# A change to a kernel

A Trainium2 kernel in Tile for eight cores. Each change is traced through the code before it is run; then its result is given, and at the end why.

## The inputs

From the reference program:

~~~python
kernel_name = 'mk_xattn_ffn_d1_seqx_r8_83caf0'
~~~

The reference program's inputs, by name, type and shape, before any split over the cores:

~~~text
x: bfloat16 [32, 64, 512]
ctx_4096: bfloat16 [32, 64, 512]
L0_xattn_Wq: bfloat16 [512, 64]
L0_xattn_Wk: bfloat16 [512, 64]
L0_xattn_Wv: bfloat16 [512, 64]
L0_xattn_Wo: bfloat16 [64, 512]
L0_xattn_bo: bfloat16 [64]
L0_xattn_g: bfloat16 [1, 64, 1]
L0_ffn_U_top: bfloat16 [512, 64]
L0_ffn_S_top: bfloat16 [64]
L0_ffn_Vh_top: bfloat16 [64, 512]
L0_ffn_U_tail: bfloat16 [512, 448]
L0_ffn_S_tail: bfloat16 [448]
L0_ffn_Vh_tail: bfloat16 [448, 512]
L0_ffn_U_tail_r: bfloat16 [512, 4]
L0_ffn_S_tail_r: bfloat16 [4]
L0_ffn_Vh_tail_r: bfloat16 [4, 512]
L0_ffn_alpha: bfloat16 [64]
L0_ffn_beta: bfloat16 [64]
L0_ffn_D: bfloat16 [4]
L0_ffn_R: bfloat16 [4, 4]
L0_ffn_bias: bfloat16 [512]
~~~

## The kernel

This version passes the check below.

~~~python
import concourse.bass as bass
import concourse.tile as tile
from concourse import mybir
from concourse.libnrt import PhysicalAddress
from concourse.replica_groups import get_dma_mask_from_physical, logical_to_physical_core_id
BF = mybir.dt.bfloat16
F32 = mybir.dt.float32
AF = mybir.ActivationFunctionType
ALU = mybir.AluOpType
AX = mybir.AxisListType
ET = mybir.EngineType
ALL = ("core_a", "core_b", "hbm")
def input_shard_spec():
    return {
        "x": (ALL, None, None),
        "ctx_4096": (ALL, None, None),
        "L0_ffn_U_top": (ALL, None),
        "L0_ffn_U_tail": (ALL, None),
        "L0_ffn_U_tail_r": (ALL, None),
    }
def kernel(tc: tile.TileContext, ins: dict, outs: list) -> None:
    nc = tc.nc
    out = outs[0]
    I = {k.replace("L0_xattn_", "").replace("L0_ffn_", ""): v for k, v in ins.items()}
    with (
        nc.allow_low_precision("bf16 intermediates"),
        nc.allow_non_contiguous_dma("small parameter vectors"),
        tc.tile_pool(name="per", bufs=1) as per,
        tc.tile_pool(name="wk", bufs=2) as wkp,
        tc.tile_pool(name="lg", bufs=2, space=bass.MemoryType.PSUM) as lgp,
        tc.tile_pool(name="acc", bufs=2, space=bass.MemoryType.PSUM) as accp,
        tc.tile_pool(name="atp", bufs=1, space=bass.MemoryType.PSUM) as atp,
        tc.tile_pool(name="smp", bufs=1, space=bass.MemoryType.PSUM) as smp,
        tc.manual_schedule(),
    ):
        def T(name, shape, dt=BF):
            return per.tile(shape, dt, name=name)
        def acc(dt=F32, n=512):
            return accp.tile([128, n], dt, name="acc" if dt == F32 else "accb", tag="acc")
        V_, S_, G_, A_, P_ = nc.vector, nc.sync, nc.gpsimd, nc.scalar, nc.tensor
        ctx = [T(f"ctx{P}", [128, 512]) for P in range(2)]
        xin = [T(f"xin{P}", [128, 512]) for P in range(2)]
        wk, wq, wv = (T(n, [128, 4, 64]) for n in ("wk", "wq", "wv"))
        wo = T("wo", [64, 512])
        V = T("V", [128, 4, 512])
        U = T("U", [64, 512])
        Vr = T("Vr", [4, 512])
        Rm = T("Rm", [4, 4])
        sS = T("sS", [128, 4])
        sab = T("sab", [64, 2])
        sr = T("sr", [4, 2])
        g_bc = T("g_bc", [128, 64])
        bo_r = T("bo_r", [1, 64])
        bias_bc = T("bias_bc", [128, 512])
        def pair(t, P):
            return t[2 * P:2 * P + 2, :, :].rearrange("b c n -> (b c) n")
        def rows(w):
            return w[:, :].rearrange("(j p) c -> p j c", p=128)
        ident = T("ident", [128, 128])
        sel2 = T("sel2", [128, 2])
        ones = T("ones", [128, 1])
        one_r = T("one_r", [1, 128])
        c512 = T("c512", [128, 128])
        mhalf = T("mhalf", [128, 8], F32)
        wobd = T("wobd", [128, 4, 2, 64])
        Gbd = T("Gbd", [128, 8, 128])
        warm = T("warm", [128, 512])
        UrT = T("UrT", [4, 64])
        sums = smp.tile([128, 512], F32, name="sums")
        V_.memset(warm[:], 0.0)
        V_.memset(ones[:], 1.0)
        V_.memset(one_r[:], 1.0)
        V_.memset(sel2[:], 0.0)
        V_.memset(sel2[0:64, 0:1], 1.0)
        V_.memset(sel2[64:128, 1:2], 1.0)
        V_.memset(mhalf[:], -0.5)
        V_.memset(c512[:], 1.0 / 512)
        V_.memset(wobd[:], 0.0)
        V_.memset(Gbd[:], 0.0)
        G_.memset(ident[:], 0.0)
        G_.affine_select(out=ident[:], in_=ident[:], compare_op=ALU.not_equal, fill=1.0, base=0, pattern=[[-1, 128]], channel_multiplier=1)
        S_.dma_start(out=wk[:], in_=rows(I["Wk"]))
        A_.dma_start(out=ctx[0][:], in_=pair(I["ctx_4096"], 0))
        S_.dma_start(out=xin[0][:], in_=pair(I["x"], 0))
        A_.dma_start(out=wq[:], in_=rows(I["Wq"]))
        S_.dma_start(out=xin[1][:], in_=pair(I["x"], 1))
        A_.dma_start(out=wo[:], in_=I["Wo"][:, :])
        S_.dma_start(out=wv[:], in_=rows(I["Wv"]))
        A_.dma_start(out=ctx[1][:], in_=pair(I["ctx_4096"], 1))
        G_.dma_start(out=sS[0:64, 0:1], in_=I["S_top"][:].unsqueeze(1))
        G_.dma_start(out=sab[:, 0:1], in_=I["alpha"][:].unsqueeze(1))
        G_.dma_start(out=sab[:, 1:2], in_=I["beta"][:].unsqueeze(1))
        G_.dma_start(out=sS[64:128, 0:1], in_=I["S_tail"][0:64].unsqueeze(1))
        G_.dma_start(out=sS[:, 1:4], in_=I["S_tail"][64:448].rearrange("(j p) -> p j", p=128))
        S_.dma_start(out=U[:, 0:64], in_=I["U_top"][:, :])
        S_.dma_start(out=U[:, 64:512], in_=I["U_tail"][:, :])
        S_.dma_start(out=V[:, 1:4, :], in_=I["Vh_tail"][64:448, :].rearrange("(j p) n -> p j n", p=128))
        S_.dma_start(out=V[0:64, 0, :], in_=I["Vh_top"][:, :])
        S_.dma_start(out=V[64:128, 0, :], in_=I["Vh_tail"][0:64, :])
        S_.dma_start(out=sr[:, 0:1], in_=I["S_tail_r"][:].unsqueeze(1))
        S_.dma_start(out=sr[:, 1:2], in_=I["D"][:].unsqueeze(1))
        S_.dma_start(out=Rm[:], in_=I["R"][:, :])
        S_.dma_start(out=UrT[:], in_=I["U_tail_r"][:, :].rearrange("o r -> r o"))
        S_.dma_start(out=Vr[:], in_=I["Vh_tail_r"][:, :])
        S_.dma_start(out=bo_r[:], in_=I["bo"][:].unsqueeze(0))
        S_.dma_start(out=g_bc[:], in_=I["g"][0, :, 0].partition_broadcast(128))
        S_.dma_start(out=bias_bc[:], in_=I["bias"][:].partition_broadcast(128))
        xn = [T(f"xn{P}", [128, 512]) for P in range(2)]
        xc = [T(f"xc{P}", [128, 512]) for P in range(2)]
        xb = [T(f"xb{P}", [128, 512]) for P in range(2)]
        mv = T("mv", [128, 2, 2], F32)
        vpe = T("vpe", [128, 2], F32)
        rstd1 = T("rstd1", [128, 2], F32)
        def ln1_stats(P):
            st = wkp.tile([128, 6], F32, name="st")
            V_.bn_stats(out=st[:], in_=xin[P][:])
            V_.bn_aggr(out=mv[:, P, :], in_=st[:])
            V_.tensor_scalar(vpe[:, P:P + 1], mv[:, P, 1:2], 1e-5, None, op0=ALU.add)
            G_.tensor_tensor(rstd1[:, P:P + 1], vpe[:, P:P + 1], mhalf[:, 0:1], op=ALU.pow)
        def ln1_apply(P):
            V_.tensor_scalar(xn[P][:], xin[P][:], mv[:, P, 0:1], rstd1[:, P:P + 1], op0=ALU.subtract, op1=ALU.mult)
        def x_side(P):
            G_.tensor_scalar(xc[P][:], xin[P][:], mv[:, P, 0:1], None, op0=ALU.subtract)
            G_.tensor_tensor(xb[P][:], xin[P][:], bias_bc[:], op=ALU.add)
        def transpose_dup(w, name):
            ps = acc(BF)
            for j in range(4):
                for d in range(2):
                    P_.transpose(ps[64 * d:64 * d + 64, j * 128:(j + 1) * 128], w[:, j, :], ident[:])
            t = T(name, [128, 512])
            V_.tensor_copy(t[:], ps[:])
            return t
        def transpose4(src, name):
            ps = acc(BF)
            for c in range(4):
                P_.transpose(ps[:, c * 128:(c + 1) * 128], src[:, c * 128:(c + 1) * 128], ident[:])
            t = T(name, [128, 512])
            V_.tensor_copy(t[:], ps[:])
            return t
        lgt = {}
        et = {}
        def logits(tile_id):
            kind, P, i = tile_id
            ps = lgp.tile([128, 2, 512], F32, name="lg", tag="lg")
            for b in range(2):
                r = slice(64 * b, 64 * b + 64)
                if kind == "k":
                    P_.matmul(ps[:, b, :], lhsT=ctx[P][r, i * 128:(i + 1) * 128], rhs=wkT[r, :], start=True, stop=True)
                else:
                    P_.matmul(ps[:, b, :], lhsT=wqT[r, i * 128:(i + 1) * 128], rhs=xn[P][r, :], start=True, stop=True)
            lgt[tile_id] = ps
        def expo(tile_id):
            kind, P, i = tile_id
            t = T(f"e{kind}{P}{i}", [128, 2, 512])
            A_.activation(t[:], lgt[tile_id][:], AF.Exp)
            et[tile_id] = t
        aps = [None, None]
        AT = [None, None]
        MT = [None, None]
        kinv = T("kinv", [128, 2, 8], F32)
        Rall = T("Rall", [128, 2, 4, 16])
        pn = [[None] * 4 for _ in range(2)]
        def k_acc(P, c):
            if c == 0:
                aps[P] = atp.tile([128, 512], F32, name="aps")
            for b in range(2):
                P_.matmul(aps[P][64 * b:64 * b + 64, :], lhsT=ctxT[P][:, c * 128 + 64 * b:c * 128 + 64 * b + 64], rhs=et["k", P, c][:, b, :], start=(c == 0), stop=(c == 3))
        def k_evict(P):
            t = T(f"AT{P}", [128, 512])
            V_.tensor_copy(t[:], aps[P][:])
            AT[P] = t
        def k_sum(P):
            sps = sums[:, 128 + 8 * P:136 + 8 * P]
            for j in range(4):
                for b in range(2):
                    for c in range(4):
                        P_.matmul(sps[:, j * 2 + b:j * 2 + b + 1], lhsT=et["k", P, c][:, b, j * 128:(j + 1) * 128], rhs=ones[:], start=(c == 0), stop=(c == 3))
            V_.reciprocal(kinv[:, P, :], sps[:, 0:8])
        def make_MT(P):
            mps = acc()
            for h in range(8):
                pr = slice(64 * (h % 2), 64 * (h % 2) + 64)
                P_.matmul(mps[pr, (h // 2) * 128:(h // 2) * 128 + 128], lhsT=AT[P][:, h * 64:(h + 1) * 64], rhs=Gbd[:, h, :], start=True, stop=True)
            t = T(f"MT{P}", [128, 4, 2, 64])
            V_.tensor_tensor(t[:].rearrange("p j b o -> p (j b) o"), mps[:].rearrange("p (k o) -> p k o", o=64), kinv[:, P, :].unsqueeze(2).broadcast_to([128, 8, 64]), op=ALU.mult)
            MT[P] = t
        def q_sum(P, j):
            sps = sums[:, (P * 4 + j) * 16:(P * 4 + j) * 16 + 16]
            for b in range(2):
                for c in range(4):
                    k = (b * 4 + c) * 2
                    P_.matmul(sps[:, k:k + 2], lhsT=et["q", P, j][:, b, c * 128:(c + 1) * 128], rhs=sel2[:], start=True, stop=True)
            V_.reciprocal(Rall[:, P, j, :], sps[:, 0:16])
        def q_norm(P, j):
            bps = accp.tile([128, 2, 512], BF, name="bps", tag="acc")
            for b in range(2):
                for c in range(4):
                    for hp in range(2):
                        k = (b * 4 + c) * 2 + hp
                        P_.transpose(bps[64 * hp:64 * hp + 64, b, c * 128:(c + 1) * 128], Rall[:, P, j, k:k + 1].broadcast_to([128, 64]), ident[:])
            t = T(f"p{P}{j}", [128, 2, 512])
            V_.tensor_tensor(t[:], et["q", P, j][:], bps[:], op=ALU.mult)
            pn[P][j] = t
        fps_ = [None, None]
        def final(P, js):
            if fps_[P] is None:
                fps_[P] = acc()
                P_.matmul(fps_[P][:], lhsT=one_r[:], rhs=bo_r[:].unsqueeze(1).broadcast_to([1, 8, 64]), start=True, stop=False, skip_group_check=True)
            for j in js:
                for c in range(4):
                    for b in range(2):
                        k = c * 128 + b * 64
                        P_.matmul(fps_[P][:, k:k + 64], lhsT=pn[P][j][:, b, c * 128:(c + 1) * 128], rhs=MT[P][:, j, b, :], start=False, stop=(j == 3 and c == 3 and b == 1), skip_group_check=True)
        def k3(t):
            return t.rearrange("p (k o) -> p k o", o=64)
        x2_, at_, sq2_ = [None, None], [None, None], [None, None]
        def tail_a(P, act_sqrt):
            fps = fps_[P]
            sq = wkp.tile([128, 512], BF, name="sq")
            A_.activation(sq[:], fps[:], AF.Square)
            og = wkp.tile([128, 512], BF, name="og")
            V_.tensor_tensor(k3(og[:]), k3(fps[:]), g_bc[:].unsqueeze(1).broadcast_to([128, 8, 64]), op=ALU.mult)
            ss = wkp.tile([128, 8], F32, name="ss")
            V_.tensor_reduce(ss[:], k3(sq[:]), axis=AX.X, op=ALU.add)
            V_.tensor_scalar(ss[:], ss[:], 1e-24, 1.0 / 64, op0=ALU.max, op1=ALU.mult)
            rn = wkp.tile([128, 8], F32, name="rn")
            if act_sqrt:
                sr_ = wkp.tile([128, 8], F32, name="srt")
                A_.activation(sr_[:], ss[:], AF.Sqrt)
                V_.reciprocal(rn[:], sr_[:])
            else:
                G_.tensor_tensor(rn[:], ss[:], mhalf[:], op=ALU.pow)
            at = wkp.tile([128, 512], BF, name="at")
            V_.tensor_tensor(k3(at[:]), k3(og[:]), rn[:].unsqueeze(2).broadcast_to([128, 8, 64]), op=ALU.mult)
            x2 = wkp.tile([128, 512], BF, name="x2")
            V_.tensor_tensor(x2[:], at[:], xT[P][:], op=ALU.add)
            x2_[P], at_[P] = x2, at
        def tail_sq2(P):
            sq2 = wkp.tile([128, 512], BF, name="sq2")
            A_.activation(sq2[:], x2_[P][:], AF.Square)
            sq2_[P] = sq2
        def tail_b(P, act_sqrt):
            x2, at, sq2 = x2_[P], at_[P], sq2_[P]
            zps = acc()
            abps = acc(BF)
            sps = sums[:, 144 + 2 * P:146 + 2 * P]
            for c in range(4):
                cs = slice(c * 128, (c + 1) * 128)
                P_.matmul(zps[:], lhsT=x2[:, cs], rhs=wall[:, :, c * 64:(c + 1) * 64], start=(c == 0), stop=(c == 3))
            for src, k in ((x2, 0), (sq2, 1)):
                for c in range(4):
                    cs = slice(c * 128, (c + 1) * 128)
                    P_.matmul(sps[:, k:k + 1], lhsT=src[:, cs], rhs=ones[:], start=(c == 0), stop=(c == 3))
            for c in range(4):
                cs = slice(c * 128, (c + 1) * 128)
                P_.transpose(abps[:, cs], at[:, cs], ident[:])
            ms = wkp.tile([128, 2], F32, name="ms")
            V_.tensor_scalar(ms[:], sps[:, 0:2], 1.0 / 512, None, op0=ALU.mult)
            nv = wkp.tile([128, 1], F32, name="nv")
            V_.scalar_tensor_tensor(nv[:], ms[:, 0:1], ms[:, 0:1], ms[:, 1:2], op0=ALU.mult, op1=ALU.subtract)
            rs = wkp.tile([128, 1], F32, name="rs")
            vv = wkp.tile([128, 1], F32, name="vv")
            if act_sqrt:
                V_.tensor_scalar(nv[:], nv[:], 0.0, -1e-5, op0=ALU.min, op1=ALU.add)
                A_.activation(vv[:], nv[:], AF.Sqrt, scale=-1.0)
                V_.reciprocal(rs[:], vv[:])
            else:
                V_.tensor_scalar(vv[:], nv[:], -1.0, 0.0, op0=ALU.mult, op1=ALU.max)
                V_.tensor_scalar(vv[:], vv[:], 1e-5, None, op0=ALU.add)
                G_.tensor_tensor(rs[:], vv[:], mhalf[:, 0:1], op=ALU.pow)
            xa = wkp.tile([128, 512], BF, name="xa")
            V_.tensor_tensor(xa[:], abps[:], xb[P][:], op=ALU.add)
            V_.scalar_tensor_tensor(y[P][:], zps[:], rs[:], xa[:], op0=ALU.mult, op1=ALU.add)
        def make_G1():
            wops = acc(BF)
            for j in range(4):
                P_.transpose(wops[:, j * 64:(j + 1) * 64], wo[:, j * 128:(j + 1) * 128], ident[0:64, 0:64])
            for h in range(2):
                pr = slice(64 * h, 64 * h + 64)
                V_.tensor_scalar(wobd[pr, :, h, :], wops[pr, 0:256].rearrange("p (j o) -> p j o", o=64), 0.125, None, op0=ALU.mult)
        def make_G2():
            gps = acc()
            for j in range(4):
                for d in range(2):
                    P_.matmul(gps[64 * d:64 * d + 64, j * 128:(j + 1) * 128], lhsT=wv[:, j, :], rhs=wobd[:, j, :, :].rearrange("p a o -> p (a o)"), start=True, stop=True)
            Gs = T("Gs", [128, 8, 64])
            V_.tensor_copy(Gs[:], gps[:].rearrange("p (h o) -> p h o", o=64))
            for b in range(2):
                pr = slice(64 * b, 64 * b + 64)
                G_.tensor_copy(Gbd[pr, :, 64 * b:64 * b + 64], Gs[pr, :, :])
        W = {}
        def weff_s():
            s1 = T("s1", [128, 4], F32)
            G_.tensor_copy(s1[:], sS[:])
            tmp = T("tmp", [64, 1], F32)
            G_.tensor_tensor(tmp[:], sS[0:64, 0:1], sab[:, 0:1], op=ALU.mult)
            G_.tensor_tensor(tmp[:], tmp[:], sab[:, 1:2], op=ALU.add)
            G_.tensor_scalar(s1[0:64, 0:1], tmp[:], 0.0, None, op0=ALU.max)
            W["s1"] = s1
        def weff_s2():
            BdT = T("BdT", [4, 64])
            srr = T("srr", [4, 1], F32)
            G_.tensor_scalar(srr[:], sr[:, 1:2], 0.0, None, op0=ALU.max)
            G_.tensor_tensor(srr[:], srr[:], sr[:, 0:1], op=ALU.mult)
            G_.tensor_scalar(BdT[:], UrT[:], srr[:], None, op0=ALU.mult)
            W["BdT"] = BdT
        def weff_1():
            s1 = W["s1"]
            ups = acc(BF)
            for j in range(4):
                P_.transpose(ups[:, j * 64:(j + 1) * 64], U[:, j * 128:(j + 1) * 128], ident[0:64, 0:64])
            UT = T("UT", [128, 4, 64])
            V_.tensor_tensor(UT[:], ups[:, 0:256].rearrange("p (j o) -> p j o", o=64), s1[:].unsqueeze(2).broadcast_to([128, 4, 64]), op=ALU.mult)
            W["UT"] = UT
        def weff_2a():
            BdT = W["BdT"]
            P_.matmul(sums[0:4, 256:320], lhsT=Rm[:], rhs=BdT[:], start=True, stop=True)
            BRT = T("BRT", [4, 64])
            V_.tensor_copy(BRT[:], sums[0:4, 256:320])
            W["BRT"] = BRT
        def weff_2():
            UT, BRT = W["UT"], W["BRT"]
            wps = acc()
            for it in range(4):
                for j in (1, 2, 3, 0):
                    P_.matmul(wps[:, it * 64:(it + 1) * 64], lhsT=V[:, j, it * 128:(it + 1) * 128], rhs=UT[:, j, :], start=(j == 1), stop=False)
                P_.matmul(wps[:, it * 64:(it + 1) * 64], lhsT=Vr[:, it * 128:(it + 1) * 128], rhs=BRT[:], start=False, stop=True)
            wsb = T("wsb", [128, 4, 64])
            V_.tensor_copy(wsb[:].rearrange("p a o -> p (a o)"), wps[:, 0:256])
            W["wsb"] = wsb
        def weff_3():
            wsb = W["wsb"]
            cmps = sums[:, 192:256]
            for it in range(4):
                P_.matmul(cmps[:, 0:64], lhsT=c512[:], rhs=wsb[:, it, :], start=(it == 0), stop=(it == 3))
            V_.tensor_tensor(wc[:].rearrange("p (a o) -> p a o", o=64), wsb[:], cmps[:, 0:64].unsqueeze(1).broadcast_to([128, 4, 64]), op=ALU.subtract)
        wc = T("wc", [128, 256])
        wall = T("wall", [128, 8, 256])
        recv = T("recv", [128, 7, 2, 512])
        y = [T(f"y{P}", [128, 512]) for P in range(2)]
        ov = out[:, :, :].rearrange("(r q b) c n -> (b c) r q n", q=2, b=2)
        groups = [list(range(8))]
        with tc.collective(replica_groups=groups, shared_outs=[wall[:], recv[:]], sems=3) as cc:
            def gather_w():
                inc = cc.remote_dma_broadcast_einops(wall[:], wc[:], remote_sem=cc.sems[0], repeat="R p f -> S p R f")
                cc.wait_inc(cc.sems[0], inc, acquire=[wall[:]])
            def send(P):
                for arm in tc.SwitchCoreId([ET.Pool, ET.SP], n=128):
                    rank = arm.logical % 8
                    base = arm.logical - rank
                    tgt = PhysicalAddress.from_phys(logical_to_physical_core_id(base, 0))
                    if rank != 0:
                        mask = get_dma_mask_from_physical(arm.pa.phys, tgt.phys)
                        cc.remote_dma(recv[:, rank - 1, P, :], y[P][:], remote_sem=cc.sems[1 + P], pid=tgt.pnc, routing_id=tgt.rid, dma_engine_mask=mask)
                    else:
                        tot = 0
                        for r in range(1, 8):
                            src = logical_to_physical_core_id(base + r, 0)
                            tot += bin(get_dma_mask_from_physical(src, tgt.phys)).count("1")
                        nc.sync.dma_start(out=ov[:, 0, P, :], in_=y[P][:])
                        cc.wait_inc(cc.sems[1 + P], tot, acquire=[recv[:, :, P, :]])
                        nc.sync.dma_start(out=ov[:, 1:8, P, :], in_=recv[:, :, P, :])
            def setT(lst, P, src, name):
                return lambda: lst.__setitem__(P, transpose4(src[P], name))
            def keep_warm(n, w=512):
                t = lgp.tile([128, 2, 512], F32, name="lg", tag="lg")
                for _ in range(n):
                    P_.matmul(t[:, 0, 0:w], lhsT=warm[:, 0:128], rhs=warm[:, 0:w], start=True, stop=True)
            keep_warm(5)
            wkT = transpose_dup(wk, "wkT")
            keep_warm(4, 256)
            ctxT = [None, None]
            xT = [None, None]
            order = [("k", 0, 0), ("k", 0, 1), ("q", 0, 0), ("k", 0, 2), ("q", 0, 1), ("k", 0, 3), ("q", 0, 2), ("k", 1, 0),
                     ("q", 0, 3), ("k", 1, 1), ("q", 1, 0), ("k", 1, 2), ("q", 1, 1), ("k", 1, 3), ("q", 1, 2), ("q", 1, 3)]
            ln1_stats(0)
            logits(order[0])
            weff_s()
            ctxT[0] = transpose4(ctx[0], "ctxT0")
            logits(order[1])
            wqT = transpose_dup(wq, "wqT")
            ln1_apply(0)
            ex = {
                0: [lambda: ln1_stats(1)],
                1: [setT(ctxT, 1, ctx, "ctxT1"), make_G1, lambda: ln1_apply(1)],
                2: [weff_s2, make_G2, weff_1],
                3: [weff_2a],
                4: [weff_2],
                5: [weff_3, gather_w, lambda: k_evict(0), lambda: x_side(0)],
                6: [lambda: k_sum(0), lambda: make_MT(0), lambda: x_side(1)],
                8: [setT(xT, 0, xc, "xT0")],
                10: [lambda: final(0, [0, 1, 2, 3])],
                11: [lambda: tail_a(0, False)],
                12: [setT(xT, 1, xc, "xT1")],
                13: [lambda: k_evict(1)],
                14: [lambda: k_sum(1), lambda: make_MT(1)],
                15: [lambda: tail_sq2(0), lambda: tail_b(0, False), lambda: send(0)],
            }
            for i, t in enumerate(order):
                expo(t)
                if i + 2 < len(order):
                    logits(order[i + 2])
                if i and order[i - 1][0] == "q":
                    q_norm(*order[i - 1][1:])
                if t[0] == "k":
                    k_acc(*t[1:])
                else:
                    q_sum(*t[1:])
                for f in ex.get(i, []):
                    f()
            dummy = T("dummy", [128, 1], F32)
            A_.activation(dummy[:], ones[:], AF.Sqrt)
            q_norm(1, 3)
            final(1, [0, 1, 2, 3])
            tail_a(1, True)
            keep_warm(8)
            tail_sq2(1)
            tail_b(1, True)
            send(1)
~~~

## The check

Each version is built for the chip and then run in the instruction-level simulator with its race detector on. The run must end, and the outputs must be finite and agree with the reference within bounds. A version can fail by a data race, a semaphore race, a deadlock, NaN or inf, wrong values, a read of memory that it has not written, or a refusal by the build. The simulator fills memory that was never written with NaN and refuses most reads of bytes that still belong to an earlier tile. Tile gives a tile its slot at its first write; tiles of one tag take their slots in the order in which the code first writes them, while other ready work may be reordered; a deadlock over slots is found when the kernel is built.

## Change 1, to the kernel above

~~~diff
--- before.py
+++ after.py
@@ -169,13 +169,13 @@
             t = T(f"AT{P}", [128, 512])
             V_.tensor_copy(t[:], aps[P][:])
             AT[P] = t
-        def k_sum(P):
+        def k_sum(P, c):
             sps = sums[:, 128 + 8 * P:136 + 8 * P]
             for j in range(4):
                 for b in range(2):
-                    for c in range(4):
-                        P_.matmul(sps[:, j * 2 + b:j * 2 + b + 1], lhsT=et["k", P, c][:, b, j * 128:(j + 1) * 128], rhs=ones[:], start=(c == 0), stop=(c == 3))
-            V_.reciprocal(kinv[:, P, :], sps[:, 0:8])
+                    P_.matmul(sps[:, j * 2 + b:j * 2 + b + 1], lhsT=et["k", P, c][:, b, j * 128:(j + 1) * 128], rhs=ones[:], start=False, stop=(c == 3), skip_group_check=True)
+            if c == 3:
+                V_.reciprocal(kinv[:, P, :], sps[:, 0:8])
         def make_MT(P):
             mps = acc()
             for h in range(8):
@@ -189,7 +189,7 @@
             for b in range(2):
                 for c in range(4):
                     k = (b * 4 + c) * 2
-                    P_.matmul(sps[:, k:k + 2], lhsT=et["q", P, j][:, b, c * 128:(c + 1) * 128], rhs=sel2[:], start=True, stop=True)
+                    P_.matmul(sps[:, k:k + 2], lhsT=et["q", P, j][:, b, c * 128:(c + 1) * 128], rhs=sel2[:], start=False, stop=True, skip_group_check=True)
             V_.reciprocal(Rall[:, P, j, :], sps[:, 0:16])
         def q_norm(P, j):
             bps = accp.tile([128, 2, 512], BF, name="bps", tag="acc")
@@ -204,7 +204,7 @@
         fps_ = [None, None]
         def final(P, js):
             if fps_[P] is None:
-                fps_[P] = acc()
+                fps_[P] = acc() if P == 0 else lgp.tile([128, 2, 512], F32, name="lg", tag="lg")[:, 0, :]
                 P_.matmul(fps_[P][:], lhsT=one_r[:], rhs=bo_r[:].unsqueeze(1).broadcast_to([1, 8, 64]), start=True, stop=False, skip_group_check=True)
             for j in js:
                 for c in range(4):
@@ -214,7 +214,8 @@
         def k3(t):
             return t.rearrange("p (k o) -> p k o", o=64)
         x2_, at_, sq2_ = [None, None], [None, None], [None, None]
-        def tail_a(P, act_sqrt):
+        rn_, og_, rs_, xa_, z_, ab_ = {}, {}, {}, {}, {}, {}
+        def t1(P, act_sqrt):
             fps = fps_[P]
             sq = wkp.tile([128, 512], BF, name="sq")
             A_.activation(sq[:], fps[:], AF.Square)
@@ -230,19 +231,22 @@
                 V_.reciprocal(rn[:], sr_[:])
             else:
                 G_.tensor_tensor(rn[:], ss[:], mhalf[:], op=ALU.pow)
+            rn_[P], og_[P] = rn, og
+        def t2(P):
             at = wkp.tile([128, 512], BF, name="at")
-            V_.tensor_tensor(k3(at[:]), k3(og[:]), rn[:].unsqueeze(2).broadcast_to([128, 8, 64]), op=ALU.mult)
+            V_.tensor_tensor(k3(at[:]), k3(og_[P][:]), rn_[P][:].unsqueeze(2).broadcast_to([128, 8, 64]), op=ALU.mult)
             x2 = wkp.tile([128, 512], BF, name="x2")
             V_.tensor_tensor(x2[:], at[:], xT[P][:], op=ALU.add)
-            x2_[P], at_[P] = x2, at
-        def tail_sq2(P):
             sq2 = wkp.tile([128, 512], BF, name="sq2")
-            A_.activation(sq2[:], x2_[P][:], AF.Square)
-            sq2_[P] = sq2
-        def tail_b(P, act_sqrt):
+            x2_[P], at_[P], sq2_[P] = x2, at, sq2
+        def t3(P):
             x2, at, sq2 = x2_[P], at_[P], sq2_[P]
-            zps = acc()
-            abps = acc(BF)
+            A_.activation(sq2[:], x2[:], AF.Square)
+            if P == 0:
+                zps, abps = acc(), acc(BF)
+            else:
+                zps = lgp.tile([128, 2, 512], F32, name="lg", tag="lg")[:, 0, :]
+                abps = acc(BF)
             sps = sums[:, 144 + 2 * P:146 + 2 * P]
             for c in range(4):
                 cs = slice(c * 128, (c + 1) * 128)
@@ -250,27 +254,33 @@
             for src, k in ((x2, 0), (sq2, 1)):
                 for c in range(4):
                     cs = slice(c * 128, (c + 1) * 128)
-                    P_.matmul(sps[:, k:k + 1], lhsT=src[:, cs], rhs=ones[:], start=(c == 0), stop=(c == 3))
+                    P_.matmul(sps[:, k:k + 1], lhsT=src[:, cs], rhs=ones[:], start=False, stop=(c == 3), skip_group_check=True)
             for c in range(4):
                 cs = slice(c * 128, (c + 1) * 128)
                 P_.transpose(abps[:, cs], at[:, cs], ident[:])
+            z_[P], ab_[P] = zps, abps
+        def t4(P, act_sqrt):
+            sps = sums[:, 144 + 2 * P:146 + 2 * P]
             ms = wkp.tile([128, 2], F32, name="ms")
             V_.tensor_scalar(ms[:], sps[:, 0:2], 1.0 / 512, None, op0=ALU.mult)
             nv = wkp.tile([128, 1], F32, name="nv")
             V_.scalar_tensor_tensor(nv[:], ms[:, 0:1], ms[:, 0:1], ms[:, 1:2], op0=ALU.mult, op1=ALU.subtract)
             rs = wkp.tile([128, 1], F32, name="rs")
             vv = wkp.tile([128, 1], F32, name="vv")
+            nw = wkp.tile([128, 1], F32, name="nw")
+            V_.tensor_scalar(nw[:], nv[:], 0.0, -1e-5, op0=ALU.min, op1=ALU.add)
             if act_sqrt:
-                V_.tensor_scalar(nv[:], nv[:], 0.0, -1e-5, op0=ALU.min, op1=ALU.add)
-                A_.activation(vv[:], nv[:], AF.Sqrt, scale=-1.0)
-                V_.reciprocal(rs[:], vv[:])
+                A_.activation(vv[:], nw[:], AF.Sqrt, scale=-1.0)
             else:
-                V_.tensor_scalar(vv[:], nv[:], -1.0, 0.0, op0=ALU.mult, op1=ALU.max)
-                V_.tensor_scalar(vv[:], vv[:], 1e-5, None, op0=ALU.add)
+                G_.tensor_scalar(vv[:], nw[:], -1.0, None, op0=ALU.mult)
                 G_.tensor_tensor(rs[:], vv[:], mhalf[:, 0:1], op=ALU.pow)
             xa = wkp.tile([128, 512], BF, name="xa")
-            V_.tensor_tensor(xa[:], abps[:], xb[P][:], op=ALU.add)
-            V_.scalar_tensor_tensor(y[P][:], zps[:], rs[:], xa[:], op0=ALU.mult, op1=ALU.add)
+            V_.tensor_tensor(xa[:], ab_[P][:], xb[P][:], op=ALU.add)
+            if act_sqrt:
+                V_.reciprocal(rs[:], vv[:])
+            rs_[P], xa_[P] = rs, xa
+        def t5(P):
+            V_.scalar_tensor_tensor(y[P][:], z_[P][:], rs_[P][:], xa_[P][:], op0=ALU.mult, op1=ALU.add)
         def make_G1():
             wops = acc(BF)
             for j in range(4):
@@ -314,7 +324,7 @@
             W["UT"] = UT
         def weff_2a():
             BdT = W["BdT"]
-            P_.matmul(sums[0:4, 256:320], lhsT=Rm[:], rhs=BdT[:], start=True, stop=True)
+            P_.matmul(sums[0:4, 256:320], lhsT=Rm[:], rhs=BdT[:], start=False, stop=True, skip_group_check=True)
             BRT = T("BRT", [4, 64])
             V_.tensor_copy(BRT[:], sums[0:4, 256:320])
             W["BRT"] = BRT
@@ -332,7 +342,7 @@
             wsb = W["wsb"]
             cmps = sums[:, 192:256]
             for it in range(4):
-                P_.matmul(cmps[:, 0:64], lhsT=c512[:], rhs=wsb[:, it, :], start=(it == 0), stop=(it == 3))
+                P_.matmul(cmps[:, 0:64], lhsT=c512[:], rhs=wsb[:, it, :], start=False, stop=(it == 3), skip_group_check=True)
             V_.tensor_tensor(wc[:].rearrange("p (a o) -> p a o", o=64), wsb[:], cmps[:, 0:64].unsqueeze(1).broadcast_to([128, 4, 64]), op=ALU.subtract)
         wc = T("wc", [128, 256])
         wall = T("wall", [128, 8, 256])
@@ -366,54 +376,57 @@
                 t = lgp.tile([128, 2, 512], F32, name="lg", tag="lg")
                 for _ in range(n):
                     P_.matmul(t[:, 0, 0:w], lhsT=warm[:, 0:128], rhs=warm[:, 0:w], start=True, stop=True)
-            keep_warm(5)
+            keep_warm(4)
+            P_.matmul(sums[:, 511:512], lhsT=warm[:, 0:128], rhs=ones[:], start=True, stop=True, skip_group_check=True)
             wkT = transpose_dup(wk, "wkT")
-            keep_warm(4, 256)
+            wqT = transpose_dup(wq, "wqT")
             ctxT = [None, None]
             xT = [None, None]
             order = [("k", 0, 0), ("k", 0, 1), ("q", 0, 0), ("k", 0, 2), ("q", 0, 1), ("k", 0, 3), ("q", 0, 2), ("k", 1, 0),
                      ("q", 0, 3), ("k", 1, 1), ("q", 1, 0), ("k", 1, 2), ("q", 1, 1), ("k", 1, 3), ("q", 1, 2), ("q", 1, 3)]
             ln1_stats(0)
+            keep_warm(2, 256)
             logits(order[0])
             weff_s()
             ctxT[0] = transpose4(ctx[0], "ctxT0")
             logits(order[1])
-            wqT = transpose_dup(wq, "wqT")
             ln1_apply(0)
             ex = {
                 0: [lambda: ln1_stats(1)],
-                1: [setT(ctxT, 1, ctx, "ctxT1"), make_G1, lambda: ln1_apply(1)],
-                2: [weff_s2, make_G2, weff_1],
-                3: [weff_2a],
-                4: [weff_2],
-                5: [weff_3, gather_w, lambda: k_evict(0), lambda: x_side(0)],
-                6: [lambda: k_sum(0), lambda: make_MT(0), lambda: x_side(1)],
-                8: [setT(xT, 0, xc, "xT0")],
-                10: [lambda: final(0, [0, 1, 2, 3])],
-                11: [lambda: tail_a(0, False)],
-                12: [setT(xT, 1, xc, "xT1")],
-                13: [lambda: k_evict(1)],
-                14: [lambda: k_sum(1), lambda: make_MT(1)],
-                15: [lambda: tail_sq2(0), lambda: tail_b(0, False), lambda: send(0)],
+                1: [setT(ctxT, 1, ctx, "ctxT1"), lambda: ln1_apply(1)],
+                2: [make_G1, make_G2, weff_s2],
+                4: [weff_1, weff_2a],
+                6: [weff_2, lambda: k_evict(0)],
+                7: [weff_3, gather_w, lambda: x_side(0), lambda: make_MT(0)],
+                8: [setT(xT, 0, xc, "xT0"), lambda: x_side(1)],
+                10: [lambda: final(0, [0, 1, 2, 3]), lambda: t1(0, False)],
+                12: [setT(xT, 1, xc, "xT1"), lambda: t2(0)],
+                13: [lambda: t3(0)],
+                14: [lambda: k_evict(1), lambda: t4(0, False), lambda: make_MT(1), lambda: t5(0), lambda: send(0)],
             }
             for i, t in enumerate(order):
                 expo(t)
                 if i + 2 < len(order):
                     logits(order[i + 2])
-                if i and order[i - 1][0] == "q":
-                    q_norm(*order[i - 1][1:])
                 if t[0] == "k":
                     k_acc(*t[1:])
                 else:
                     q_sum(*t[1:])
+                if i and order[i - 1][0] == "q":
+                    q_norm(*order[i - 1][1:])
+                if t[0] == "k":
+                    k_sum(*t[1:])
                 for f in ex.get(i, []):
                     f()
             dummy = T("dummy", [128, 1], F32)
             A_.activation(dummy[:], ones[:], AF.Sqrt)
+            final(1, [0, 1, 2])
             q_norm(1, 3)
-            final(1, [0, 1, 2, 3])
-            tail_a(1, True)
-            keep_warm(8)
-            tail_sq2(1)
-            tail_b(1, True)
+            final(1, [3])
+            t1(1, True)
+            keep_warm(6)
+            t2(1)
+            t3(1)
+            t4(1, True)
+            t5(1)
             send(1)
~~~

### Trace

1. Hunks, in order.
- `k_sum(P, c)`: one chunk per call, `start=False`, reciprocal at c == 3; `sums` columns 128–143.
- `q_sum`: `start=False`; `sums` columns 0–127.
- `final`: for P=1 the output comes from the `lg` tag, first bank.
- `tail_a`/`tail_sq2`/`tail_b` become `t1`..`t5`; new dicts, new `nw`; z of P=1 in `lg`; `sums` 144–147 with `start=False`.
- `weff_2a`, `weff_3`: `start=False` on columns 256–319 and 192–255.
- Prologue: a `start=True` matmul to column 511, fewer warm matmuls, `wqT` earlier.
- `ex` table and loop order rearranged; the end is split.

2. Written bits of the `sums` bank. The only `start=True` left there is `P_.matmul(sums[:, 511:512], lhsT=warm[:, 0:128], rhs=ones[:], start=True, ...)`. Its output spans 128 partitions and one column. The Trainium skill's PSUM page says such a first matmul clears the bits of the whole 2 KiB bank over every quadrant it writes, so all 512 columns of all four quadrants are clear. `smp` has one buffer and one tile, so no other tile uses that bank. Its operands `warm` and `ones` are written by the first two memsets.

3. Does any two-group overlap make an add out of an intended overwrite? The q columns are (P*4+j)*16: first 0–15, a middle one (P=1, j=0) 64–79, last (1,3) 112–127. k takes 128–135 and 136–143. Tail takes 144–145 and 146–147. Then 192–255, 256–319 and 511. All are disjoint. The skill's warning about bits kept per quadrant matters only for partitions 0–3 at 256–319, and no other writer uses those columns.

4. Accumulation by hand. k_sum(0,0) at trip 0: eight columns, bit clear, so overwrite. c=1 at trip 1, c=2 at trip 3 and c=3 at trip 5 add. In between, q_sum(0,0) at trip 2 is `start=False`, so it cannot clear the k bits. For q_sum each column pair is written once, as an overwrite. `weff_3` overwrites at it=0, then adds three times. `t3` overwrites at c=0, then adds. No `start=True` remains in the bank during these groups, and uninitialised words are overwritten rather than added to.

5. PE writes against Vector reads in the `sums` bank now interleave more. All go through one tile, and Tile serialises same-bank accesses of two engines within a tensor. Each such wait points to an earlier instruction in the printed order, so no cycle arises here.

6. Producers before consumers, trip by trip. Order indices: k00=0, k01=1, q00=2, k02=3, q01=4, k03=5, q02=6, k10=7, q03=8, k11=9, q10=10, k12=11, q11=12, k13=13, q12=14, q13=15.
- kinv[0] is made at 5, AT[0] at 6, MT[0] at 7; Gbd at 2.
- `weff_s2` runs at 2, before `weff_2a` at 4; `weff_1` at 4, `weff_2` at 6, `weff_3` and `gather_w` at 7. `wall` is read first at 13.
- `x_side(0)` at 7 feeds xT0 at 8; `x_side(1)` at 8 feeds xT1 at 12.
- q_norm(0,3) runs at 9, so final(0) at 10 has all pn[0].
- After the loop `final(1, [0, 1, 2])` uses q_norm trips 11, 13 and 15; j=3 follows `q_norm(1, 3)`.
- `wqT` is assigned before `logits(order[2])` at trip 0.

7. `atp` has one buffer. k_acc(1,0) at trip 7 starts a new `aps`; its predecessor is last read by `k_evict(0)` at trip 6. Earlier in program order, so it frees.

8. `acc` has two slots. At 13: bps(1,1), then `zps, abps = acc(), acc(BF)`. abps waits for the Vector multiply of bps, issued earlier. At 14 comes `t4(0)`, then `make_MT(1)`, then `t5(0)`. Question: zps is still unread when `make_MT(1)` writes a third tile, and `t5(0)` follows the MT multiply on Vector; does this lock? abps has its last read in `V_.tensor_tensor(xa[:], ab_[P][:], ...)` within `t4(0)`, ahead of `make_MT(1)`. Slots are allotted from a free pool at first write, so the abps slot serves it. Under strict rotation it would wait on `t5(0)` and lock. The free-pool rule closes this, though it is the tightest place.

9. After that: bps(1,2) at 15 needs a slot freed by the MT multiply or by `t5(0)`, both earlier. bps(1,3) and abps of P=1 likewise follow reads already issued.

10. `lg` has two slots. Tiles: warm(4), warm(2), logits 0, logits 1, then each logits i+2 after expo(i). At the end, fps[1] follows expo 14, keep_warm(6) follows expo 15, and zps[1] needs the fps or warm slot; fps is last read in `t1(1, True)`, before `t3(1)`. No cycle. Banks stay at 4+2+1+1 = 8. Slicing `[:, 0, :]` gives a [128, 512] one-bank output, and `[:]` and `k3` fit that shape.

11. Arithmetic of `t4`. nv = mean² − E[x²] = −var. `nw` = min(nv, 0) − 1e-5 = −(var+eps). P=0: vv = −nw, then pow −0.5 on GpSimd, all SBUF. P=1: Sqrt with scale −1, then reciprocal, written before `t5(1)`. Both agree with the former formulas.

12. `wkp` tiles: each name is made once per P with two buffers. `sq2` is created in `t2`, written in `t3` by the activation and read after it. `nw` adds a few bytes; there is no space question.

13. `send(0)` moves from trip 15 to the end of 14. y[0] is written by `t5(0)` just before it. Rank 0 may hold Pool or SP in the wait, but the later printed work (q_norm, final, `t1(1, True)`, `t4(1, True)`) gives Pool nothing except `send(1)`. Peers reach their own send without depending on rank 0 beyond the earlier gather. The semaphores `cc.sems[1 + P]` and their counts are untouched.

14. Weighing: no fault is reached. The riskiest accesses are the interleaved groups in `sums`, closed by the column-511 `start=True` matmul, and the third `acc` tile at trip 14, closed by the xa read of abps ahead of it. The forecast is that the version passes, with the slot choice as the main residual doubt.

Verdict before the run: it passes the check (chance of passing: 81 in 100).

### Result

The version passed the check.

## Why change 1 passed

A near version deadlocked:

~~~text
concourse.bass_interp.DeadlockException: Deadlock detected!
Tile acc_769 (needed by I-770, InstMatmult from kernel.py::183) is waiting for a slot of tag 'acc' (without tag= or offset=, a tile's tag is its name) of pool 'acc' (bufs=2); all of that tag's slots are held by acc_751, accb_752.
If the tiles on a line above must be live at the same time, raise bufs= for their tag or give some of them another tag.
Core 0, ins I-771, InstMatmult from kernel.py::183 deadlocked waiting for instruction I-770, InstMatmult from kernel.py::183 to start in instruction I-771
[cut]
~~~

From that version to this one:

~~~diff
--- before.py
+++ after.py
@@ -402,6 +402,6 @@
                 10: [lambda: final(0, [0, 1, 2, 3]), lambda: t1(0, False)],
                 12: [setT(xT, 1, xc, "xT1"), lambda: t2(0)],
-                14: [lambda: k_evict(1), lambda: t3(0), lambda: make_MT(1)],
-                15: [lambda: t4(0, False)],
+                13: [lambda: t3(0)],
+                14: [lambda: k_evict(1), lambda: t4(0, False), lambda: make_MT(1), lambda: t5(0), lambda: send(0)],
             }
             for i, t in enumerate(order):
@@ -423,6 +423,4 @@
             final(1, [0, 1, 2])
             q_norm(1, 3)
-            t5(0)
-            send(0)
             final(1, [3])
             t1(1, True)
~~~

The tightest place is trip 14, where P=0's tail and `make_MT(1)` compete for the two slots of tag `acc`. `t3(0)` at trip 13 first writes `zps, abps = acc(), acc(BF)`. `make_MT(1)` then needs a third tile through `mps = acc()`.

What keeps this right is `lambda: t4(0, False)` placed ahead of `make_MT(1)`. Inside it, `V_.tensor_tensor(xa[:], ab_[P][:], xb[P][:], op=ALU.add)` is the last read of abps, so that slot becomes free while zps stays live until `t5(0)`.

The near version wrote `lambda: t3(0), lambda: make_MT(1)` at 14, `t4(0, False)` at 15, and `t5(0)` only after `q_norm(1, 3)`. Its message says `acc_769` waits while `acc_751, accb_752` hold both slots. By name and order these are zps and abps, and the waiting matmul at `kernel.py::183` is the one in `make_MT`, counting from the diff's hunk headers. Both releasing reads were written after the tile that needed a slot, and under `tc.manual_schedule()` each engine issues in written order, so on Vector both stand behind the MT multiply, which needs that tile, and neither slot could be freed in time.

The rule comes from the stated slot behaviour, the `tc.manual_schedule()` in the kernel and the message. The `sums` bank is safe for a separate reason: one `start=True` matmul to column 511 precedes every group, and all later groups use disjoint columns without it.

On a chip. No chip run of this version is shown, and a pass in the simulator leaves that open.

The trace in hindsight. Step 8 decided it: the read of abps in `t4(0)` precedes `make_MT(1)`. The passing build settles its doubt about strict rotation, since mps could take the abps slot while zps was live.

Step 2, "all 512 columns of all four quadrants are clear": the matmul sets column 511's bit again, so 511 columns stay clear, which includes every column used.

Step 12, "each name is made once per P": `srt` is made only under `act_sqrt`, so once, for P=1.

Step 13, "Rank 0 may hold Pool or SP in the wait": `cc.wait_inc` here executes nothing and holds no engine; what waits is the later `nc.sync.dma_start` that reads `recv`, so Pool is not held by it.

To carry over. When a tail is split into stages and interleaved with other users of a two-slot PSUM tag, list for each new tile which held tile has its last access written earlier in the code; under `tc.manual_schedule()`, the last access of at least one held tile must not stand behind work that needs the third tile.
